# A change to a kernel

A Trainium2 kernel in raw Bass. Each change is traced through the code before it is run; then its result is given, and at the end why.

## The inputs

From the reference program:

~~~python
kernel_name = 'mk_sandwich_d1_jaxref_r4_f09347'
_drawn_inputs = setup_inputs
def setup_inputs(seed: int=0):
    np.random.seed(seed)
    _w = jnp.asarray
    def _L0_attn_setup():
        import jax, jax.numpy as jnp
        import numpy as np
        B, L, D, H = (4, 1024, 512, 16)
        HD = D // H
        EPS = 1e-09
        def phi(x):
            return jax.nn.elu(x) + 1.0
        key = jax.random.key(seed)
        k1, k2, k3 = jax.random.split(key, 3)
        x = jax.random.normal(k1, (B, L, D), dtype=jnp.float32)
        W_qkv = jax.random.normal(k2, (3 * D, D), dtype=jnp.float32) * D ** (-0.5)
        W_out = jax.random.normal(k3, (D, D), dtype=jnp.float32) * D ** (-0.5)
        return {'x': x, 'W_qkv': W_qkv, 'W_out': W_out}
    _L0_attn_in = _L0_attn_setup()
    def _L0_ffn_setup():
        import jax, jax.numpy as jnp
        import numpy as np
        GROUP_SIZE = 64
        def ternary_quant(w_fp32, g=GROUP_SIZE):
            w = w_fp32.astype(jnp.bfloat16)
            w_g = w.reshape(-1, g)
            scale = jnp.clip(jnp.mean(jnp.abs(w_g), axis=-1, keepdims=True), 1e-08, None)
            q = jnp.clip(jnp.round(w_g / scale), -1, 1)
            w_hat = (q * scale).reshape(w.shape)
            return w + jax.lax.stop_gradient(w_hat - w)
        def rms_norm(x):
            eps = jnp.finfo(x.dtype).eps.astype(jnp.float32)
            xf = x.astype(jnp.float32)
            inv = jax.lax.rsqrt(jnp.mean(xf * xf, axis=-1, keepdims=True) + eps)
            return (xf * inv).astype(x.dtype)
        key = jax.random.key(seed)
        k1, k2, k3 = jax.random.split(key, 3)
        B, S, D = (2, 512, 512)
        H = 4 * D
        x = jax.random.normal(k1, (B, S, D), dtype=jnp.float32).astype(jnp.bfloat16)
        w_gate_up = jax.random.normal(k2, (2 * H, D), dtype=jnp.float32) * 0.02
        w_proj = jax.random.normal(k3, (D, H), dtype=jnp.float32) * 0.02
        return {'x': x, 'w_gate_up': w_gate_up, 'w_proj': w_proj}
    _L0_ffn_in = _L0_ffn_setup()
    _d = {'L0_attn_x': _L0_attn_in['x'], 'L0_attn_W_qkv': _L0_attn_in['W_qkv'], 'L0_attn_W_out': _L0_attn_in['W_out'], 'L0_ffn_w_gate_up': _L0_ffn_in['w_gate_up'], 'L0_ffn_w_proj': _L0_ffn_in['w_proj']}
    _x0 = _d['L0_attn_x']
    _d['L0_attn_x'] = jax.random.normal(jax.random.fold_in(jax.random.key(seed), 1), (4, 1024, 512), dtype=_x0.dtype)
    del _x0
    return _d
def setup_inputs(seed=0):
    import zlib
    import numpy as np
    out = dict(_drawn_inputs(seed))
    spreads = {}
    factors = {}
    for name, (base, spread) in spreads.items():
        noise = np.random.default_rng([zlib.crc32(name.encode()), seed]).standard_normal(out[name].shape)
        drawn = base * np.exp(spread * noise) if base else spread * noise
        out[name] = jnp.asarray(drawn.astype(out[name].dtype))
    for name, factor in factors.items():
        out[name] = (out[name] * factor).astype(out[name].dtype)
    return out
~~~

## The kernel

This version passes the check below. Parts that the changes do not touch are left out, as marked.

~~~python
from contextlib import ExitStack
import concourse.bass as bass
from concourse import mybir
F32 = mybir.dt.float32
F32R = mybir.dt.float32r
BF16 = mybir.dt.bfloat16
FP16 = mybir.dt.float16
ALU = mybir.AluOpType
ACT = mybir.ActivationFunctionType
AX_X = mybir.AxisListType.X
P = 128
# ... lines 12 to 23 stand in the diff
    FF = w_proj.shape[1]
    KD = D // P
    N = 512
    NT = N // P
    NC = B * L // N
    NG = 3 * KD
    MT = FF // P
# ... lines 31 to 33 left out
    BEHIND = 4
# ... lines 35 to 38 left out
    with ctx:
# ... lines 40 to 42 left out
        def sb(name, shape, dt, offset=None):
            size = 1
            for n in shape[1:]:
                size *= n
            size *= 2 if dt in (BF16, FP16) else 4
            at = place["at"] if offset is None else offset
            if offset is None:
                place["at"] = at + (size + 31) // 32 * 32
                assert place["at"] <= limit, (name, place["at"], limit)
            return nc.alloc_sbuf_tensor_at(name, shape, dt, offset=at)
        def sem(name):
            return ctx.enter_context(nc.semaphore(name))
# ... lines 55 to 84 left out
        x3t_b = sb("x3t_b", [P, 2, KD, N], FP16)
        xnt_b = sb("xnt_b", [P, 2, KD, N], F32R, at_wproj)
        outt_b = sb("outt_b", [P, 2, KD, N], F32R, at_wproj + 2 * MT * D)
        x1_b = sb("x1_b", [P, NT, D], F32, at_sets + 4 * NT * D)
# ... lines 89 to 97 left out
        def hid_of(f, part, m):
            return hid_b[m][:, part] if f == 1 else hid[:, part, m % HR]
        def ht_of(f):
            return ht_b if f == 1 else ht
        def acc_of(f):
            return acc_b if f == 1 else acc
        ident_f = sb("ident_f", [P, P], F32)
        ident_b = sb("ident_b", [P, P], BF16)
        unit_b = sb("unit_b", [P, P], BF16)
        diag = sb("diag", [P, 2, P], BF16)
        row_max = sb("row_max", [P, MT, 2], F32)
        row_bound = sb("row_bound", [P, MT], F32)
        shrink = sb("shrink", [P, MT], F32)
        grow = sb("grow", [P, MT], F32)
        columns = sb("columns", [P, 2 + 2 * NT], F32)
        ones, mhalf = columns[:, 0:1], columns[:, 1:2]
# ... lines 114 to 128 left out
        BATCHES = [("gu", 0), ("gu", 1)]
        for i in range(MT // 2):
            BATCHES += [("gu", m) for m in (2 * i + 2, 2 * i + 3) if m < MT] + [("proj", i)]
        NBATCH = len(BATCHES)
        GU_AT = {m: BATCHES.index(("gu", m)) for m in range(MT)}
        PROJ_AT = {i: BATCHES.index(("proj", i)) for i in range(MT // 2)}
        TURNED = {0: [2], 1: [3], 2: [4], 3: [5]}
        for m in range(BEHIND, MT):
            n = TURNED[m - 1][-1] + 1
            TURNED[m] = [n, n + 1] if m % 2 == 0 else [n]
        assert TURNED[MT - 1] == [NBATCH - 1]
        QW = 2 * N
        QG = QW // GROUP
        RAW = 3
        PARTS = 1
# ... lines 144 to 150 stand in the diff
        RING_PLACES += [q_place(4 + i, at_outt + 4 * (2 + i) * QW) for i in range(2)]
        PLACES = [RING_PLACES[b % RING] for b in range(NBATCH)]
        ps = [ctx.enter_context(nc.psum_tensor(f"bank{b}", [P, N], F32)) for b in range(8)]
        setup_done = sem("setup_done")
        raw_a_in = [sem(f"raw_a_in{i}") for i in range(KD + 1)]
        raw_q_in = [sem(f"raw_q_in{i}") for i in range(RAW)]
# ... lines 157 to 161 left out
        q_scale = sem("q_scale")
        q_rec = sem("q_rec")
        q_y = sem("q_y")
        q_clip = sem("q_clip")
        q_tern = sem("q_tern")
        q_wh = sem("q_wh")
        q_diff = sem("q_diff")
# ... lines 169 to 174 stand in the diff
        q_out = sem("q_out")
        passed_pool, passed_dve = sem("passed_pool"), sem("passed_dve")
        x0_in = [sem(f"x0_in{t}") for t in range(NT)]
        x_loaded = sem("x_loaded")
        xres_loaded = sem("xres_loaded")
# ... lines 180 to 198 left out
        att_hi, att_lo = sem("att_hi"), sem("att_lo")
# ... lines 200 to 214 left out
        def at(per_chunk, c, i):
            return per_chunk * c + (i + 1)
        def ffn(f):
            return (FF_SECOND, 0) if f == 1 else (FF_MAIN, f - (f > 1))
# ... lines 219 to 234 left out
        def wait_group_read(eng, c, g):
            j, part = divmod(g, 3)
            if part == 2:
                eng.wait_ge(kv_done, at(KD, c, j))
            else:
                eng.wait_ge(phi_act, at(2 * KD, c, 2 * j + part))
        def weight_tiles(first, last):
            for r in range(first, last):
                bank = ps[4 + r if r < 4 else r % 4]
                if r < NG:
                    j, part = divmod(r, 3)
# ... lines 246 to 273 left out
        def _(sp):
# ... lines 275 to 280 left out
            def load_halves(first, last):
                for n in range(first, last):
                    if n >= RAW:
                        sp.wait_ge(q_wb, n - RAW + 1)
                    src = half_source(n // 2, n % 2)
                    dst = raw_q[:, n % RAW]
                    if len(src.shape) == 3:
                        dst = dst.rearrange("p (r e) -> p r e", e=P)
                    sp.dma_start(dst, src).then_inc(raw_q_in[n % RAW], 16)
            for t in range(NT):
                sp.dma_start(xn[:, t], x_ch[0][:, t]).then_inc(x0_in[t], 16)
            for i in range(KD + 1):
                load_raw(i)
            load_halves(0, RAW)
# ... lines 295 to 305 stand in the diff
            sp.wait_ge(t3_done, 2 * KD)
            sp.dma_start(xn[:], x_ch[2]).then_inc(x_loaded, 16)
            load_halves(26, 2 * NBATCH)
            sp.wait_ge(y_ready, NT)
# ... lines 310 to 324 left out
            def step(s, do):
# ... lines 326 to 328 left out
                if do.early:
                    sp.wait_ge(att_hi, KD * (s + 1))
                    sp.wait_ge(att_lo, KD * (s + 1))
# ... lines 332 to 338 left out
        def _(pe):
# ... lines 340 to 378 left out
            def group(s, g, start=False):
                j, part = divmod(g, 3)
# ... lines 381 to 388 left out
            def transpose_x1(f, wait_bank, tiles=range(KD), first_bank=0):
# ... lines 390 to 396 left out
            def gate_up_unit(bank, x, m, which):
                first_row = which * FF + m * P
                for n in range(2 * KD):
                    part, k = divmod(n, KD)
# ... lines 401 to 471 left out
            def project_att(s, t, bank=None):
                bank = ps[t] if bank is None else bank
                n = 0
                for part_o, w in ((0, wout_hi), (0, wout_lo), (1, wout_hi)):
                    for k in range(KD):
                        last = pe.matmul(bank[:], outt_of(s, part_o)[:, k, t * P:(t + 1) * P], w[:, k],
                                         start=(n == 0), stop=(n == 3 * KD - 1))
                        n += 1
                last.then_inc(out_done, 1)
# ... lines 481 to 500 left out
            def step(s, do):
# ... lines 502 to 517 left out
                for m in range(MT):
# ... lines 519 to 523 left out
                    if do.early and E_OUT <= m < E_OUT + NT:
                        t = m - E_OUT
                        if t == 0:
                            pe.wait_ge(q["h_done"], MT * c + E_OUT)
                            pe.wait_ge(att_hi, KD * (s + 1))
                            pe.wait_ge(att_lo, KD * (s + 1))
# ... lines 530 to 573 left out
            def attention_of_second():
                pe.wait_ge(xt_hi, 2 * KD)
                pe.wait_ge(xt_lo, 2 * KD)
                for g in range(NG):
# ... lines 578 to 581 left out
                    group(1, g, start=True)
                    if g == 6:
                        pe.wait_ge(att_hi, KD)
                        pe.wait_ge(att_lo, KD)
                        for t in range(NT):
# ... lines 587 to 597 stand in the diff
                        transpose_half(b, i)
                for m in range(BEHIND):
                    unit(0, m, 0)
# ... lines 601 to 606 stand in the diff
                    first, last = TURNED[m][0], TURNED[m][-1]
                    project(0, m - BEHIND)
                    unit(0, m, 0)
                    transpose_half(first, 0)
                    unit(0, m, 1)
                    if last > first:
                        transpose_half(first, 1)
                    unit(1, m - BEHIND, 0)
# ... lines 615 to 618 left out
                for m in range(MT, MT + BEHIND):
# ... lines 620 to 623 left out
                    if k == 0:
                        pe.wait_ge(q_out, 2 * NBATCH)
# ... lines 626 to 636 left out
            def attention_of_third():
# ... lines 638 to 669 left out
                pe.wait_ge(att_hi, 3 * KD)
                pe.wait_ge(att_lo, 3 * KD)
                for t in range(NT):
                    pe.wait_ge(fin_x, at(NT, 1, t))
                    project_att(2, t)
            def start():
                attention_of_first()
# ... lines 677 to 683 stand in the diff
        def _(act):
            def split_weights(first, last):
                for r, bank, hi, _, cols in weight_tiles(first, last):
                    act.wait_ge(wa_t, r + 1)
                    act.activation(hi[:, :, cols], bank[:].rearrange("p (k n) -> p k n", k=KD), ACT.Copy).then_inc(wa_hi, 1)
            def cast(b):
                wb = PLACES[b][0]
                if b >= RING:
                    act.wait_ge(q_t, 2 * (b - RING + 1))
# ... lines 693 to 696 left out
                for i in range(2):
                    n = 2 * b + i
                    act.wait_ge(raw_q_in[n % RAW], 16 * (n // RAW + 1))
                    act.activation(wb[:, i * N:(i + 1) * N], raw_q[:, n % RAW], ACT.Copy).then_inc(q_wb, 1)
            def put_half(b, i):
# ... lines 702 to 706 left out
                else:
                    if n == 0 and i == 0:
                        act.wait_ge(qkv_done, 2 * NG)
                    act.wait_ge(q_grow, n + 1)
                    act.activation(half_place(b, i), src, ACT.Copy,
                                   scale=grow[:, 2 * n + i:2 * n + i + 1]).then_inc(q_out, 1)
            def turn(b):
                kind, m = BATCHES[b]
                if kind == "gu":
                    act.wait_ge(q_shrink, m // 2 + 1)
                    if m >= 2:
                        act.wait_ge(q_t, 2 * (GU_AT[m - 2] + 1))
                    act.activation(diag[:, m % 2], unit_b[:], ACT.Copy, scale=shrink[:, m:m + 1]).then_inc(q_diag, 1)
            def turn_and_cast(b):
                if b + 2 < NBATCH:
                    turn(b + 2)
                if b + RING < NBATCH:
                    cast(b + RING)
            def split_x(c, tiles=range(KD), bank=lambda k: ps[k]):
                for k in tiles:
                    act.wait_ge(t1_done, at(KD, c, k))
                    act.activation(xnt_of(c)[:, 0, k], bank(k)[:], ACT.Copy).then_inc(xt_hi, 1)
            def features(s, j, start=False):
                tq, tk, tr, ts = sets_of(s)
                for part, (te, trl) in enumerate(((tq, tr), (tk, ts))):
# ... lines 732 to 738 left out
                    if part == 0 and not (start and s == 0 and j < 2):
                        act.wait_ge(att_lo, KD * s + j - 1)
                    act.activation(trl[:, j % 2], qkv_bank(start, g)[:], ACT.Relu).then_inc(relu_act, 1)
                    act.activation(te[:, j % 2], qkv_bank(start, g)[:], ACT.Exp).then_inc(phi_act, 1)
            def out_hi(s, j):
                act.wait_ge(att_out, at(KD, s, j))
                if j == 0 and s == 2:
                    act.wait_ge(FF_SECOND["pr_done"], MT // 2)
                if j == 0 and s == 3:
                    act.wait_ge(FF_SECOND["pr_done"], MT)
                if j == 0 and s > 3:
                    act.wait_ge(out_done, NT * s)
                act.activation(outt_of(s, 0)[:, j], sets_of(s)[2][:, j % 2], ACT.Copy).then_inc(att_hi, 1)
            def x3_hi(f, tiles=range(KD), first_bank=0, x=x3t):
                for i, k in enumerate(tiles):
                    act.wait_ge(t3_done, at(KD, f, k))
                    act.activation(x[:, 0, k], ps[first_bank + i][:], ACT.Copy).then_inc(x3t_hi, 1)
            def hidden_gate(s, m, single=MT):
# ... lines 757 to 767 left out
                act.activation(ht_of(f)[:, m % 2], pair_bank(f, m, 0, single)[:], ACT.Silu,
                               scale=1.0 / SCALE3).then_inc(q["silu_done"], 1)
            def hidden_hi(s, m):
# ... lines 771 to 773 left out
                if f == 1:
                    if m == 0:
                        act.wait_ge(att_lo, 2 * KD)
# ... lines 777 to 780 left out
                    if m == 3 * MT // 4:
                        act.wait_ge(q_t, 2 * NBATCH)
# ... lines 783 to 789 left out
                act.activation(hid_of(f, 0, m), ht_of(f)[:, m % 2], ACT.Copy).then_inc(q["h_hi"], 1)
            def hidden_square(s, m):
# ... lines 792 to 794 left out
                act.wait_ge(q["h_lo"], at(MT, c, m))
                if m == 0 and f > 1:
                    act.wait_ge(ss_done, f)
                act.activation(acc_of(f)[:] if m == 0 else h, h, ACT.Square, scale=grow[:, m:m + 1]).then_inc(q["sq_done"], 1)
# ... lines 799 to 802 left out
            def close(s, do):
                if do.next:
                    act.wait_ge(qkv_done, NG * (s + 1))
                    for k in range(KD):
                        act.wait_ge(t1_done, at(KD, s + 1, k))
                        act.activation(xnt[:, 0, k], ps[k][:], ACT.Copy).then_inc(xt_hi, 1)
            def step(s, do):
# ... lines 810 to 813 left out
                for m in range(MT):
                    hidden(s, m, do.single)
                    if do.early and E_OUT <= m < E_OUT + NT:
                        t = m - E_OUT
                        act.wait_ge(out_done, at(NT, s, t))
                        act.activation(o_last[:, t], ps[2 + t % 2][:], ACT.Copy).then_inc(o_kept, 1)
# ... lines 820 to 822 left out
                    if m in (3, 5) and do.att:
                        out_hi(s, 1 + m // 2)
                close(s, do)
            def start():
                split_weights(0, 4)
                split_x(0)
                split_weights(4, 4 * KD)
                features(0, 0, True), features(0, 1, True), split_x(1)
                out_hi(0, 0), features(0, 2, True), out_hi(0, 1), features(0, 3, True)
                cast(0), cast(1), out_hi(0, 2), features(1, 0, True)
# ... lines 833 to 841 stand in the diff
                    turn_and_cast(b), hidden_square(1, m)
                x3_hi(1, first_bank=4, x=x3t_b)
                for m in range(BEHIND, MT):
                    first, last, n = TURNED[m][0], TURNED[m][-1], m - BEHIND
                    hidden_gate(1, m), put_half(first, 0)
# ... lines 847 to 856 left out
                for m in range(MT, MT + BEHIND):
                    n = m - BEHIND
                    hidden_gate(2, n), hidden_square(2, n - 1), split_x(2, (m - MT,), lambda k: ps[3]), hidden_hi(2, n)
                hidden_square(2, MT - 1)
                features(2, 0, True), features(2, 1, True), out_hi(2, 0), features(2, 2, True)
                out_hi(2, 1), features(2, 3, True), out_hi(2, 2)
                act.wait_ge(qkv_done, 3 * NG)
                split_x(3, bank=lambda k: ps[4 + k])
                out_hi(2, 3)
            start()
# ... lines 867 to 875 stand in the diff
            def part(a, i):
                return a[:, i * QW // PARTS:(i + 1) * QW // PARTS].rearrange("p (g e) -> p g e", e=GROUP)
            def spread(a, i):
                groups = a[:, i * QG // PARTS:(i + 1) * QG // PARTS]
                return groups.unsqueeze(2).to_broadcast([P, QG // PARTS, GROUP])
            def divide(b):
# ... lines 882 to 888 stand in the diff
                for i in range(PARTS):
                    pool.tensor_tensor(part(yq, i), part(yq, i), spread(gsc[:, b % RING], i), ALU.mult).then_inc(q_wh, 1)
            def rstd(which, c):
                q = LN[which]
                pool.wait_ge(q["var_s"], 2 * (c + 1))
                pool.tensor_tensor(q["rstd"][:], q["var"][:], mhalf[:].to_broadcast([P, NT]), ALU.pow).then_inc(q["rstd_s"], 1)
                pool.wait_ge(q["rstd_s"], c + 1)
                pool.tensor_tensor(q["nb"][:], q["nm"][:], q["rstd"][:], ALU.mult).then_inc(q["nb_s"], 1)
                pool.wait_ge(q["nb_s"], c + 1)
                own_instruction(pool)
            def norm_x(c):
                rstd("1", c)
                for t in range(NT):
                    pool.tensor_scalar(xn[:, t], xn[:, t], LN["1"]["rstd"][:, t:t + 1], LN["1"]["nb"][:, t:t + 1],
                                       ALU.mult, ALU.add).then_inc(xn1_ready, 1)
            def numden(s, j):
# ... lines 905 to 908 left out
                pool.tensor_tensor(tk[:, d], tq[:, d], ts[:, d], ALU.mult).then_inc(den_mul, 1)
                pool.wait_ge(den_mul, at(KD, s, j))
                own_instruction(pool)
                pool.tensor_scalar(tk[:, d], tk[:, d], 1.0, EPS_ATT, ALU.mult, ALU.add).then_inc(den_ready, 1)
                pool.wait_ge(kvc_done, at(KD, s, j))
                pool.tensor_tensor(tq[:, d], tq[:, d], tr[:, d], ALU.mult).then_inc(num_ready, 1)
            def scale_back_and_divide(b):
# ... lines 916 to 922 stand in the diff
            def finish_x1_rows(f, x1=x1):
                for t in range(NT):
                    pool.wait_ge(ln2_x, at(NT, f, t))
                    own_instruction(pool)
                    pool.tensor_scalar(x1[:, t], x1[:, t], 1.0, LN["2"]["nb"][:, t:t + 1], ALU.mult, ALU.add).then_inc(x1_ready, 1)
            def norm_x1(s, x1=x1, early=False):
                f = s - 1
                rstd("3", f)
# ... lines 931 to 940 left out
                for t in range(NT):
                    pool.tensor_scalar(xn[:, t], x1[:, t], LN["3"]["rstd"][:, t:t + 1], LN["3"]["nb"][:, t:t + 1],
                                       ALU.mult, ALU.add).then_inc(xn3_ready, 1)
            def add_square(f, m):
                q, c = ffn(f)
                acc = acc_of(f)
                if m >= 1:
                    pool.wait_ge(q["sq_done"], at(MT, c, m))
                    if m > 1:
                        pool.wait_ge(q["acc_done"], (MT - 1) * c + m - 1)
                    pool.tensor_tensor(acc[:], acc[:], ht_of(f)[:, m % 2], ALU.add).then_inc(q["acc_done"], 1)
            def close(s, do):
# ... lines 953 to 965 left out
                for t in range(NT):
                    pool.wait_ge(fin_x, at(NT, f, t))
                    own_instruction(pool)
                    pool.tensor_scalar(y[:, t], x1_of[:, t], 1.0, LN["f"]["nb"][:, t:t + 1], ALU.mult, ALU.add).then_inc(y_ready, 1)
            def step(s, do):
                if do.att:
                    finish_x1(s - 1), numden(s, 0), norm_x1(s), numden(s, 1), numden(s, 2), numden(s, 3)
                for m in range(MT):
                    add_square(s - 1, m)
                    if m == 9 and do.next:
                        norm_x(s + 1)
                    if do.early and m == E_ADD:
                        finish_x1(s, x1_last)
                    if do.early and m == E_NORM:
                        norm_x1(s + 1, x1=x1_last, early=True)
# ... lines 981 to 1007 stand in the diff
            start()
            run_steps(pool, step)
        @block.vector
        def _(dve):
            def split_weights(first, last):
                for r, bank, hi, lo, cols in weight_tiles(first, last):
                    dve.wait_ge(wa_hi, r + 1)
                    dve.tensor_tensor(lo[:, :, cols], bank[:].rearrange("p (k n) -> p k n", k=KD),
                                      hi[:].bitcast(F32)[:, :, cols], ALU.subtract).then_inc(wa_lo, 1)
            def scale(b):
                if b < NBATCH:
                    scale_sums(b), scale_rest(b)
# ... lines 1020 to 1057 stand in the diff
                if b >= NBATCH:
                    return
                wb, yq = PLACES[b]
                dve.wait_ge(q_wh, PARTS * (b + 1))
                dve.tensor_tensor(yq[:], yq[:], wb[:], ALU.subtract).then_inc(q_diff, 1)
            def stats(which, c, src, wait):
# ... lines 1064 to 1072 left out
                dve.tensor_scalar(q["nm"][:], q["mv"][:, :, 0], -1.0, None, ALU.mult).then_inc(q["var_s"], 1)
                if which == "f":
                    dve.wait_ge(ss_read, c + 1)
                    dve.tensor_tensor(q["var"][:], q["mv"][:, :, 1], ss_eps[c == 1], ALU.add).then_inc(q["var_s"], 1)
                else:
                    eps = EPS_LN * (D // HEADS) if which == "2" else EPS_LN
                    scale = SCALE3 ** -2 if which == "3" else 1.0
                    dve.tensor_scalar(q["var"][:], q["mv"][:, :, 1], eps, scale, ALU.add, ALU.mult).then_inc(q["var_s"], 1)
# ... lines 1081 to 1091 left out
            def front_features(s, j):
                tq, tk, tr, ts = sets_of(s)
                d = j % 2
                dve.wait_ge(phi_act, at(2 * KD, s, 2 * j))
                dve.scalar_tensor_tensor(tq[:, d], tq[:, d], 1.0, tr[:, d], ALU.min, ALU.add).then_inc(phiq, 1)
                dve.wait_ge(phi_act, at(2 * KD, s, 2 * j + 1))
                dve.scalar_tensor_tensor(tk[:, d], tk[:, d], 1.0, ts[:, d], ALU.min, ALU.add).then_inc(phik, 1)
            def front_products(s, j, start=False):
                tq, tk, tr, ts = sets_of(s)
                d = j % 2
                dve.wait_ge(qkv_done, at(NG, s, 3 * j + 2))
                dve.wait_ge(phiq, at(KD, s, j))
                dve.wait_ge(phik, at(KD, s, j))
                dve.tensor_tensor(tr[:, d], tk[:, d], qkv_bank(start, 3 * j + 2)[:], ALU.mult).then_inc(kv_done, 1)
            def front_sums(s, j, odd):
# ... lines 1107 to 1112 left out
                dve.tensor_tensor_scan(ts[:, d], one, tk[:, d], carry[:, 1, j:j + 1] if odd else 0.0,
                                       ALU.mult, ALU.add).then_inc(kc_done, 1)
                dve.wait_ge(kv_done, at(KD, s, j))
                dve.tensor_tensor_scan(tr[:, d], one, tr[:, d], carry[:, 0, j:j + 1] if odd else 0.0,
                                       ALU.mult, ALU.add).then_inc(kvc_done, 1)
# ... lines 1118 to 1121 left out
            def back_reciprocal(s, j):
                tq, tk, tr, ts = sets_of(s)
                d = j % 2
                dve.wait_ge(den_ready, at(KD, s, j))
                dve.reciprocal(tk[:, d], tk[:, d]).then_inc(rec_done, 1)
            def back_output(s, j):
                tq, tk, tr, ts = sets_of(s)
                d = j % 2
                dve.wait_ge(num_ready, at(KD, s, j))
                dve.wait_ge(rec_done, at(KD, s, j))
                dve.wait_ge(carry_done, 2 * KD * s + 2 * (j + 1))
                dve.tensor_tensor(tr[:, d], tq[:, d], tk[:, d], ALU.mult).then_inc(att_out, 1)
            def back_lo(s, j):
                tq, tk, tr, ts = sets_of(s)
                d = j % 2
                dve.wait_ge(att_hi, at(KD, s, j))
                dve.tensor_tensor(outt_of(s, 1)[:, j], tr[:, d], outt_of(s, 0).bitcast(F32)[:, j], ALU.subtract).then_inc(att_lo, 1)
# ... lines 1139 to 1141 left out
            def stats_att(s, first_bank=0):
                stats("2", s, lambda t: ps[first_bank + t][:], lambda t: dve.wait_ge(out_done, at(NT, s, t)))
            def add_ln2(f, x1=x1, o=lambda t: ps[t][:]):
                dve.wait_ge(xres_loaded, 16 * (f + 1))
                dve.wait_ge(LN["2"]["rstd_s"], f + 1)
                for t in range(NT):
                    dve.scalar_tensor_tensor(x1[:, t], o(t), LN["2"]["rstd"][:, t:t + 1], x1[:, t],
                                             ALU.mult, ALU.add).then_inc(ln2_x, 1)
            def stats_x1(f, x1=x1):
                stats("3", f, lambda t: x1[:, t], lambda t: dve.wait_ge(x1_ready, at(NT, f, t)))
            def x3_lo(f, tiles=range(KD), first_bank=0, x=x3t):
                for i, k in enumerate(tiles):
                    dve.wait_ge(x3t_hi, at(KD, f, k))
                    dve.tensor_tensor(x[:, 1, k], ps[first_bank + i][:], x[:, 0, k], ALU.subtract).then_inc(x3t_lo, 1)
# ... lines 1156 to 1158 left out
            def hidden_value(f, m, single=MT):
                q, c = ffn(f)
                h = ht_of(f)[:, m % 2]
                dve.wait_ge(q["silu_done"], at(MT, c, m))
                dve.wait_ge(q["up_done"], at(MT, c, m))
                dve.tensor_tensor(h, h, pair_bank(f, m, 1, single)[:], ALU.mult).then_inc(q["h_done"], 1)
            def hidden_lo(f, m):
                q, c = ffn(f)
                dve.wait_ge(q["h_hi"], at(MT, c, m))
                dve.tensor_tensor(hid_of(f, 1, m), ht_of(f)[:, m % 2], hid_of(f, 0, m), ALU.subtract).then_inc(q["h_lo"], 1)
            def split_x(c, tiles=range(KD), bank=lambda k: ps[k]):
                x = xnt_of(c)
                for k in tiles:
                    dve.wait_ge(xt_hi, at(KD, c, k))
                    dve.tensor_tensor(x[:, 1, k], bank(k)[:], x[:].bitcast(F32)[:, 0, k], ALU.subtract).then_inc(xt_lo, 1)
            def read_square_sums(f):
                dve.wait_ge(ss_done, f + 1)
                dve.tensor_scalar(ss_eps[f == 1], ps[3][:, 0:NT], EPS_LN / FF,
                                  EPS_LN * EPS_RMS * SCALE_H ** 2, ALU.mult, ALU.add).then_inc(ss_read, 1)
            def add_final(f, x1=x1, first_bank=4):
                dve.wait_ge(LN["f"]["rstd_s"], f + 1)
                for t in range(NT):
                    dve.scalar_tensor_tensor(x1[:, t], ps[first_bank + t][:], LN["f"]["rstd"][:, t:t + 1], x1[:, t],
                                             ALU.mult, ALU.add).then_inc(fin_x, 1)
# ... lines 1183 to 1226 left out
            def tile(s, j):
                d = (s, j + 1) if j < KD - 1 else (s + 1, 0)
                back_reciprocal(s, j)
                front_features(*d), front_products(*d, True)
                back_output(s, j)
                front_sums(*d, d[0] % 2 == 1)
                back_lo(s, j)
            def start():
                stats_x(0)
                split_weights(0, 4)
# ... lines 1237 to 1271 stand in the diff
                        dve.wait_ge(FF_MAIN["pr_done"], MT)
                def before_second(t):
                    if t == 0:
# ... lines 1275 to 1281 stand in the diff
                        stats("f", 0, lambda t: ps[4 + t][:], before_first)
                add_final(0)
                front_features(2, 0), read_square_sums(1), front_products(2, 0, True), front_sums(2, 0, False)
                tile(2, 0), tile(2, 1), stats_x(3), tile(2, 2)
                split_x(3, bank=lambda k: ps[4 + k])
                stats("f", 1, lambda t: ps[t][:], before_second)
                back_reciprocal(2, 3)
                dve.wait_ge(back_x1, 16)
                add_final(1, first_bank=0)
# ... lines 1291 to 1314 left out
~~~

## The check

Each version is built for the chip and then run in the instruction-level simulator with its race detector on. The run must end, and the outputs must be finite and agree with the reference within bounds. A version can fail by a data race, a semaphore race, a deadlock, NaN or inf, wrong values, a read of memory that it has not written, or a refusal by the build. The simulator fills memory that was never written with NaN and refuses most reads of bytes that still belong to an earlier tile.

## Change 1, to the kernel above

~~~diff
--- before.py
+++ after.py
@@ -12,12 +12,12 @@
 EPS_LN = 1e-5
 EPS_ATT = 1e-9
 EPS_RMS = 2.0 ** -23
-ROUND = 1.5 * 2.0 ** 23
+GROUP = 64
+ROUND = 1.5 * 2.0 ** 23 / GROUP
 SCALE3 = 256.0
-UNIT = 2.0 ** -12
+UNIT = 2.0 ** -12 * GROUP ** 2
 SCALE_H = SCALE3 * UNIT
 LEADING_BIT = 2.0 ** 23 + 1.0
-GROUP = 64
 HEADS = 16
 def sandwich_kernel(nc, x_in, w_qkv, w_out, w_gu, w_proj, out):
     B, L, D = x_in.shape
@@ -144,7 +144,7 @@
         RING = 6
         raw_q = sb("raw_q", [P, RAW, N], F32)
         gsc = sb("gsc", [P, RING, QG], BF16)
-        grs = sb("grs", [P, RING, QG], F32)
+        grs = sb("grs", [P, RING, QG, 2], F32)
         def q_place(i, offset):
             return (sb(f"wb{i}", [P, QW], BF16, offset), sb(f"yq{i}", [P, QW], BF16, offset + 2 * QW))
         RING_PLACES = [q_place(i, at_xnt + 4 * i * QW) for i in range(4)]
@@ -169,6 +169,7 @@
         q_t = sem("q_t")
         q_max = sem("q_max")
         q_bound = sem("q_bound")
+        q_power = sem("q_power")
         q_shrink = sem("q_shrink")
         q_grow = sem("q_grow")
         q_diag = sem("q_diag")
@@ -295,11 +296,11 @@
             sp.wait_ge(t1_done, KD)
             sp.dma_start(xn[:], x_ch[1]).then_inc(x_loaded, 16)
             sp.dma_start(x1[:], x_ch[0]).then_inc(xres_loaded, 16)
-            load_halves(RAW, 12)
+            load_halves(RAW, 15)
             sp.wait_ge(att_hi, 2 * KD)
             sp.wait_ge(att_lo, 2 * KD)
             sp.dma_start(x1_b[:], x_ch[1]).then_inc(xres_loaded, 16)
-            load_halves(12, 22)
+            load_halves(15, 22)
             sp.wait_ge(x1_ready, 2 * NT)
             sp.dma_start(out_ch[1], x1_b[:]).then_inc(kept_x1, 16)
             load_halves(22, 26)
@@ -587,11 +588,6 @@
                             project_att(0, t)
                 pe.wait_ge(ln2_x, NT)
                 transpose_x1(0, lambda k: None)
-                pe.wait_ge(att_hi, 2 * KD)
-                pe.wait_ge(att_lo, 2 * KD)
-                for t in range(NT):
-                    wait_group_read(pe, 1, 8 + t)
-                    project_att(1, t, ps[4 + t])
             def feed_forward_of_both():
                 for b in (0, 1):
                     for i in range(2):
@@ -601,6 +597,12 @@
                     transpose_half(TURNED[m][0], 0)
                     unit(0, m, 1)
                     transpose_half(TURNED[m][0], 1)
+                    if m == 0:
+                        pe.wait_ge(att_hi, 2 * KD)
+                        pe.wait_ge(att_lo, 2 * KD)
+                        for t in range(NT):
+                            wait_group_read(pe, 1, 8 + t)
+                            project_att(1, t, ps[4 + t])
                 pe.wait_ge(ln2_x, 2 * NT)
                 transpose_x1(1, lambda k: None, first_bank=4)
                 for m in range(BEHIND, MT):
@@ -677,7 +679,7 @@
                 attention_of_second()
                 feed_forward_of_both()
                 attention_of_third()
-            pe.wait_ge(setup_done, 8)
+            pe.wait_ge(setup_done, 9)
             start()
             run_steps(pe, step)
         @block.scalar
@@ -833,9 +835,9 @@
                 cast(2), out_hi(0, 3), features(1, 1, True)
                 cast(3), out_hi(1, 0), features(1, 2, True)
                 cast(4), out_hi(1, 1), features(1, 3, True)
-                cast(5), out_hi(1, 2), x3_hi(0), out_hi(1, 3), turn(0), turn(1)
-                for b in (0, 1):
-                    put_half(b, 0), put_half(b, 1), turn_and_cast(b)
+                cast(5), turn(0), turn(1), out_hi(1, 2), x3_hi(0)
+                put_half(0, 0), put_half(0, 1), turn_and_cast(0), out_hi(1, 3)
+                put_half(1, 0), put_half(1, 1), turn_and_cast(1)
                 for m in range(BEHIND):
                     b = TURNED[m][0]
                     hidden_gate(1, m), put_half(b, 0), hidden_hi(1, m), put_half(b, 1)
@@ -867,9 +869,9 @@
             run_steps(act, step)
         @block.gpsimd
         def _(pool):
-            for n, (t, v) in enumerate(((ident_f, 0.0), (ident_b, 0.0), (unit_b, 0.0), (ones, 1.0), (mhalf, -0.5))):
+            for n, (t, v) in enumerate(((ident_f, 0.0), (ident_b, 0.0), (unit_b, 0.0), (ones, 1.0), (mhalf, -0.5), (grs, GROUP * 1e-8))):
                 pool.memset(t[:], v).then_inc(setup_done, 1)
-            pool.wait_ge(setup_done, 5)
+            pool.wait_ge(setup_done, 6)
             for t, v in ((ident_f, 1.0), (ident_b, 1.0), (unit_b, UNIT)):
                 pool.affine_select(out=t[:], in_=t[:], compare_op=ALU.not_equal, fill=v, base=0,
                                    pattern=[[-1, P]], channel_multiplier=1).then_inc(setup_done, 1)
@@ -882,7 +884,16 @@
                 wb, yq = PLACES[b]
                 pool.wait_ge(q_rec, b + 1)
                 for i in range(PARTS):
-                    pool.tensor_tensor(part(yq, i), part(wb, i), spread(grs[:, b % RING], i), ALU.mult).then_inc(q_y, 1)
+                    pool.tensor_tensor(part(yq, i), part(wb, i), spread(grs[:, b % RING, :, 0], i), ALU.mult).then_inc(q_y, 1)
+            def row_power(i):
+                pair = slice(2 * i, 2 * i + 2)
+                bound, power, rest = row_bound[:, pair], grow[:, pair], shrink[:, pair]
+                pool.wait_ge(q_bound, i + 1)
+                pool.tensor_scalar(power, bound, LEADING_BIT, None, ALU.mult).then_inc(q_power, 1)
+                pool.wait_ge(q_power, 2 * i + 1)
+                pool.tensor_tensor(rest, power, bound, ALU.subtract).then_inc(q_power, 1)
+                pool.wait_ge(q_power, 2 * i + 2)
+                pool.tensor_tensor(power, power, rest, ALU.subtract).then_inc(q_grow, 1)
             def scale_back(b):
                 yq = PLACES[b][1]
                 pool.wait_ge(q_tern, b + 1)
@@ -916,7 +927,15 @@
                 if b + 2 < NBATCH:
                     scale_back(b + 2)
                 if b + 4 < NBATCH:
-                    divide(b + 4)
+                    power_and_divide(b + 4)
+            def power_and_divide(b):
+                divide(b)
+                if BATCHES[b][0] == "gu" and BATCHES[b][1] % 2 == 1:
+                    row_power(BATCHES[b][1] // 2)
+            def hidden_lo(f, m):
+                q, c = ffn(f)
+                pool.wait_ge(q["h_hi"], at(MT, c, m))
+                pool.tensor_tensor(hid_of(f, 1, m), ht_of(f)[:, m % 2], hid_of(f, 0, m), ALU.subtract).then_inc(q["h_lo"], 1)
             def finish_x1(f, x1=x1):
                 rstd("2", f)
                 finish_x1_rows(f, x1)
@@ -981,27 +1000,33 @@
                 close(s, do)
             def start():
                 norm_x(0), numden(0, 0), norm_x(1), numden(0, 1), numden(0, 2), numden(0, 3)
-                numden(1, 0), numden(1, 1), finish_x1(0), numden(1, 2), norm_x1(1), numden(1, 3)
-                divide(0), divide(1), scale_back(0), divide(2), scale_back(1), divide(3)
-                scale_back(2), divide(4), rstd("2", 1), scale_back(3), divide(5), finish_x1_rows(1, x1_b)
+                numden(1, 0), divide(0), numden(1, 1), rstd("2", 0), finish_x1_rows(0)
+                divide(1), row_power(0), scale_back(0), norm_x1(1), numden(1, 2), divide(2), scale_back(1)
+                numden(1, 3), divide(3), row_power(1), scale_back(2), divide(4), scale_back(3), divide(5)
                 for m in range(BEHIND):
                     b = TURNED[m][0]
+                    scale_back(b + 2)
+                    if m == 0:
+                        rstd("2", 1)
                     if m == 1:
+                        finish_x1_rows(1, x1_b)
+                    if m == 2:
                         norm_x1(2, x1_b)
-                    scale_back(b + 2), divide(b + 4), add_square(0, m)
+                    power_and_divide(b + 4), add_square(0, m)
                 for m in range(BEHIND, MT):
-                    b = TURNED[m][0]
-                    scale_back_and_divide(b)
-                    add_square(0, m)
+                    b, n = TURNED[m][0], m - BEHIND
+                    scale_back_and_divide(b), hidden_lo(1, n), add_square(0, m)
                     if TURNED[m][-1] > b:
                         scale_back_and_divide(b + 1)
-                    add_square(1, m - BEHIND)
-                    if m == 11:
+                    if n > 0:
+                        add_square(1, n - 1)
+                    if m == MT - 1:
                         norm_x(2)
                 for m in range(MT - BEHIND, MT):
+                    hidden_lo(1, m), add_square(1, m - 1)
                     if m == MT - 1:
                         rstd("f", 0)
-                    add_square(1, m)
+                add_square(1, MT - 1)
                 close(1, Step(1))
                 numden(2, 0), numden(2, 1), norm_x(3), numden(2, 2), numden(2, 3)
                 close(2, Step(2))
@@ -1020,38 +1045,35 @@
             def scale_sums(b):
                 if b < NBATCH:
                     dve.wait_ge(q_wb, 2 * (b + 1))
-                    dve.tensor_reduce(grs[:, b % RING], PLACES[b][0][:].rearrange("p (g e) -> p g e", e=GROUP), AX_X, ALU.add,
+                    dve.tensor_reduce(grs[:, b % RING, :, 0], PLACES[b][0][:].rearrange("p (g e) -> p g e", e=GROUP), AX_X, ALU.add,
                                       apply_absolute_value=True).then_inc(q_sum, 1)
             def scale_rest(b):
                 if b >= NBATCH:
                     return
-                sums, scales = grs[:, b % RING], gsc[:, b % RING]
+                scales = gsc[:, b % RING]
                 dve.wait_ge(q_sum, b + 1)
-                dve.tensor_scalar(scales, sums, 1.0 / GROUP, 1e-8, ALU.mult, ALU.max).then_inc(q_scale, 1)
+                dve.tensor_reduce(scales, grs[:, b % RING], AX_X, ALU.max).then_inc(q_scale, 1)
                 dve.wait_ge(q_scale, b + 1)
-                dve.reciprocal(sums, scales).then_inc(q_rec, 1)
+                dve.reciprocal(grs[:, b % RING, :, 0], scales).then_inc(q_rec, 1)
                 kind, m = BATCHES[b]
                 if kind == "gu":
                     dve.tensor_reduce(row_max[:, m], scales.rearrange("p (h g) -> p h g", h=2), AX_X, ALU.max).then_inc(q_max, 1)
                     if m % 2 == 1:
-                        row_scales(m // 2)
-            def row_scales(i):
+                        dve.wait_ge(q_max, m + 1)
+                        dve.tensor_reduce(row_bound[:, m - 1:m + 1], row_max[:, m - 1:m + 1], AX_X, ALU.mult).then_inc(q_bound, 1)
+            def row_shrink(i):
                 pair = slice(2 * i, 2 * i + 2)
-                bound, power, rest = row_bound[:, pair], grow[:, pair], shrink[:, pair]
-                dve.wait_ge(q_max, 2 * (i + 1))
-                dve.tensor_tensor(bound, row_max[:, pair, 0], row_max[:, pair, 1], ALU.mult).then_inc(q_bound, 1)
-                dve.wait_ge(q_bound, 2 * i + 1)
-                dve.scalar_tensor_tensor(rest, bound, LEADING_BIT, bound, ALU.mult, ALU.subtract).then_inc(q_bound, 1)
-                dve.wait_ge(q_bound, 2 * i + 2)
-                dve.scalar_tensor_tensor(power, bound, LEADING_BIT, rest, ALU.mult, ALU.subtract).then_inc(q_grow, 1)
                 dve.wait_ge(q_grow, i + 1)
-                dve.reciprocal(rest, power).then_inc(q_shrink, 1)
+                dve.reciprocal(shrink[:, pair], grow[:, pair]).then_inc(q_shrink, 1)
+            def shrink_turned(b):
+                if b < NBATCH and BATCHES[b][0] == "gu" and BATCHES[b][1] % 2 == 1:
+                    row_shrink(BATCHES[b][1] // 2)
             def ternary(b):
                 if b >= NBATCH:
                     return
                 y = PLACES[b][1][:]
                 dve.wait_ge(q_y, PARTS * (b + 1))
-                dve.tensor_scalar(y, y, 1.0, -1.0, ALU.min, ALU.max).then_inc(q_clip, 1)
+                dve.tensor_scalar(y, y, 1.0 / GROUP, -1.0 / GROUP, ALU.min, ALU.max).then_inc(q_clip, 1)
                 dve.wait_ge(q_clip, b + 1)
                 dve.tensor_scalar(y, y, ROUND, ROUND, ALU.add, ALU.subtract).then_inc(q_tern, 1)
             def diff(b):
@@ -1237,35 +1259,34 @@
                 split_x(0)
                 split_weights(4, 4 * KD)
                 front(0, 0, False, True), stats_x(1)
-                tile(0, 0), split_x(1), tile(0, 1), tile(0, 2), tile(0, 3), tile(1, 0)
+                tile(0, 0), split_x(1), tile(0, 1), tile(0, 2), tile(0, 3)
+                scale(0), tile(1, 0), scale(1)
                 stats_att(0)
-                back_reciprocal(1, 1), add_ln2(0), front_features(1, 2), front_products(1, 2, True)
-                back_output(1, 1), front_sums(1, 2, True), back_lo(1, 1)
+                back_reciprocal(1, 1), front_features(1, 2), front_products(1, 2, True), ternary(0)
+                back_output(1, 1), front_sums(1, 2, True)
+                add_ln2(0), back_lo(1, 1), row_shrink(0)
                 stats_x1(0)
-                tile(1, 2)
-                back_reciprocal(1, 3), back_output(1, 3), x3_lo(0), back_lo(1, 3)
-                scale(0), scale(1), ternary(0), scale(2), ternary(1), diff(0), scale(3), ternary(2), diff(1)
-                stats_att(1, 4)
-                scale(4), ternary(3), diff(2)
-                add_ln2(1, x1_b, lambda t: ps[4 + t][:])
-                scale(5)
+                scale(2), tile(1, 2), ternary(1), diff(0), scale(3)
+                back_reciprocal(1, 3), x3_lo(0), back_output(1, 3), row_shrink(1), ternary(2), back_lo(1, 3)
+                diff(1), scale(4), ternary(3), diff(2), scale(5)
                 for m in range(BEHIND):
                     b = TURNED[m][0]
                     hidden_value(0, m), diff(b + 1), hidden_lo(0, m), ternary(b + 2)
                     if m == 0:
+                        stats_att(1, 4)
+                    if m == 1:
+                        add_ln2(1, x1_b, lambda t: ps[4 + t][:])
+                    if m == 2:
                         stats_x1(1, x1_b)
-                    if m == BEHIND - 1:
-                        x3_lo(1, first_bank=4, x=x3t_b)
-                    scale(b + 4)
+                    shrink_turned(b + 3), scale(b + 4)
+                x3_lo(1, first_bank=4, x=x3t_b)
                 for m in range(BEHIND, MT):
                     n, b = m - BEHIND, TURNED[m][0]
-                    twice = TURNED[m][-1] > b
                     hidden_value(0, m), diff(b + 1), hidden_lo(0, m), ternary(b + 2)
-                    if twice:
-                        scale(b + 4), hidden_value(1, n), diff(b + 2), hidden_lo(1, n), ternary(b + 3), scale(b + 5)
-                    else:
-                        hidden_value(1, n), scale_sums(b + 4), hidden_lo(1, n), scale_rest(b + 4)
-                    if m == 9:
+                    shrink_turned(b + 3), scale(b + 4), hidden_value(1, n)
+                    if TURNED[m][-1] > b:
+                        diff(b + 2), ternary(b + 3), shrink_turned(b + 4), scale(b + 5)
+                    if m == MT - 2:
                         stats_x(2)
                 def before_first(t):
                     if t == 0:
@@ -1275,7 +1296,7 @@
                         dve.wait_ge(FF_SECOND["pr_done"], MT)
                 for m in range(MT, MT + BEHIND):
                     n = m - BEHIND
-                    hidden_value(1, n), split_x(2, (m - MT,), lambda k: ps[3]), hidden_lo(1, n)
+                    hidden_value(1, n), split_x(2, (m - MT,), lambda k: ps[3])
                     if m == MT + 1:
                         read_square_sums(0)
                     if m == MT + 2:
~~~

### Trace

1. The hunks in order:
   - Constants: `GROUP` moves up. `ROUND` is divided by 64, and `UNIT` is multiplied by 4096, so `SCALE_H` is too.
   - `grs` becomes `[P, RING, QG, 2]`, and semaphore `q_power` is new.
   - SP: the load split moves from 12 to 15.
   - PE: the second chunk's `project_att` (banks 4..7) moves into trip m == 0. PE's setup wait goes from 8 to 9.
   - ACT: `turn(0), turn(1)` come before `out_hi(1, 2)`, and `out_hi(1, 3)` goes behind batch 0's `put_half`.
   - Pool: a sixth memset, `row_power`, `power_and_divide`, `hidden_lo(1, ...)` and a new order.
   - DVE: reduce-based scales and bounds, `row_shrink`, the clip at 1/64 and a new order.

2. Arithmetic of the quantiser. Scales are now max(sum, 64e-8), 64 times the old mean. The power-of-two factor leaves the bf16 rounding unchanged. y = w/(64·scale), clipped at ±1/64. `ROUND` = 1.5·2^17 has ulp 2^-6, so the rounding grid is 1/64. Multiplying by `gsc` restores q·scale.

3. Row factors. Each row maximum is 64 times larger, so bound and `grow` are 4096 times larger and `shrink` is 4096 times smaller. `UNIT` = 1, so `diag` is unchanged. `hidden_square` and the projection weights carry 4096 more, and `SCALE_H` in `read_square_sums` has the same factor, so the final norm cancels it. `row_power` computes fl(bound·LB), minus bound, and the difference: the same roundings as the old fused pair.

4. Operands. The max reduce writes bf16 from an fp32 pair. A maximum accumulates no sum. The mult reduce takes `[P, 2, 2]` to `[P, 2]` in fp32. The Trainium skill does not say whether a builder check objects to either. `row_power` and Pool's `hidden_lo` touch SBUF only, so the rule against PSUM on that engine is kept. `grs` grows by 6·16·4 = 384 bytes.

5. Is `grs[..., 1]` written before its first read? The memset increments `setup_done`. Pool's selects follow `wait_ge(setup_done, 6)`, and PE waits for 9. DVE reaches `scale(0)` after tiles that consumed PE results, so the order is transitive. The count is 6 + 3 = 9.

6. Slot reuse. `scale(b)` writes `grs[b % 6]` and `gsc[b % 6]`. DVE has by then passed `ternary(b - 6)` (waits `q_y`) and `diff(b - 6)` (waits `q_wh`). For scale(6) in trip 0, both waits for batch 0 are already passed.

7. Opening cycle, first part. ACT `turn(0)` wants `q_shrink` 1, from `row_shrink(0)`, which wants `q_grow` 1. Pool reaches `row_power(0)` after numden(1, 1), `rstd("2", 0)` and `finish_x1_rows(0)`. That last one wants `ln2_x`, and DVE issues `add_ln2(0)` before `row_shrink(0)`. DVE's `back_lo(1, 1)` wants `out_hi(1, 1)`, which ACT issues before the turns. No cycle.

8. Opening cycle, second part. `out_hi(1, 3)` now follows `turn_and_cast(0)`. turn(2) wants `q_shrink` 2, and DVE's `row_shrink(1)` stands before `back_lo(1, 3)`. `row_power(1)` wants `q_bound` 2 from scale(3), also earlier. cast(6) wants halves 12 and 13, and SP now loads through 14 before waiting for `att_lo` 8. Half 14 wants `q_wb` 12, which is cast(5). The old limit of 12 would have hung here; 15 prevents it. Half 15 serves cast(7), after `out_hi(1, 3)`.

9. First trips:
   - m = 0, b = 2: DVE runs hidden_value(0, 0), diff(3), hidden_lo, ternary(4), `stats_att(1, 4)`, scale(6). Pool runs scale_back(4), `rstd("2", 1)`, power_and_divide(6). PE issues the four projections without needing any of Pool's trip.
   - m = 1: `add_ln2(1)` precedes shrink_turned(6), whose power came in trip 0. Pool's rows then satisfy SP's `x1_ready` 8.
   - Half 22 is first needed by cast(11) at m = 3, so SP's stop before it is harmless.

10. Middle trip, m = 4, b = 6, n = 0. Pool runs scale_back(8), divide(10), hidden_lo(1, 0), add_square(0, 4), then the pair for b = 7. DVE runs ternary(8), shrink_turned(9), scale(10), hidden_value(1, 0), diff(8), ternary(9). turn(8) and turn(9) need the power of batch 9, made by Pool at m = 3. Pool's scale_back(9) wants ternary(9), which is behind hidden_value(1, 0) and needs only the gate and up results. Odd-row batches beyond 3 are 6, 9, 12 and so on, and each falls on b + 3. `q_grow` thus counts each pair once, in order.

11. Moved `hidden_lo(1, ...)`. It waits for `h_hi`, and ACT's square waits for `h_lo`. Pool's `add_square(1, n-1)` follows hidden_lo(1, n). The printed tail has ACT run square(n-1) before hi(n), so both are met. Trips n = 0..11 add up to square 10, the tail trips add 11..14, and the last call adds 15. `rstd("f", 0)` wants sums from chunk 0 only. ACT's middle-loop order (lines 847 to 856) is left out.

12. What did the removed PE block also guard? The old wait for `att_lo` 8 stood before `transpose_half(0, 0)`. DVE ran `x3_lo(0)`, which reads banks 0..3, before `back_lo(1, 3)`, so that wait also covered those reads. Now PE goes from `transpose_x1(0)` straight to transpose_half(0, 0). diff(0) precedes `x3_lo(0)` on DVE, so `q_diff` alone would not order the pair. ACT's reads are similar: put_half(0) follows the transpose. The bank and waits of `transpose_half` lie in the left-out lines 340 to 378. If it uses banks 0..3 without an `x3t_lo` wait, a PSUM race follows; no printed line settles it.

13. Banks 4..7. `wait_group_read(pe, 1, 8 + t)` moves with the block and covers groups 8..11. `transpose_x1(1, first_bank=4)` still waits for `ln2_x` 8. `outt_b` is read later than before. The gate/up half places are not printed. `put_half` to the projection weights shares `xnt_b`, guarded by `qkv_done` 2·NG.

14. In the printed opening, `xres_loaded` has two DMA increments. The second is issued after `att_lo` 8, which DVE reaches after passing its wait for 16, so the two cannot mix.

15. Weighing. Arithmetic, counters and the three traced stretches close. The riskiest new access is PE's transpose_half(0, 0) against DVE's read of banks 0..3 in `x3_lo(0)`; its closing line would be in an unseen part. The riskiest printed one, cast(6) before `out_hi(1, 3)`, is closed by `load_halves(RAW, 15)`. The forecast is a pass, with a data race as the main alternative.

Verdict before the run: it passes the check (chance of passing: 66 in 100).

### Result

The version passed the check.

## Why change 1 passed

A near version deadlocked:

~~~text
DeadlockException: Deadlock detected!
simulate(): machine quiescent with 28 timeline(s) still parked — deadlock:
  core 0 I-10097: parked on SemWait { wait: SyncWait { sync_type: semaphore, id: 174, ant_name: Some("att_hi"), wait_mode: sem_ge_imm, wait_value: Some(8), wait_reg: None }, receive_overhead_ns: 7 }
  core 0 I-176: parked on SemWait { wait: SyncWait { sync_type: semaphore, id: 174, ant_name: Some("att_hi"), wait_mode: sem_ge_imm, wait_value: Some(8), wait_reg: None }, receive_overhead_ns: 0 }
[cut]
~~~

From that version to this one:

~~~diff
--- before.py
+++ after.py
@@ -297,9 +297,9 @@
             sp.dma_start(xn[:], x_ch[1]).then_inc(x_loaded, 16)
             sp.dma_start(x1[:], x_ch[0]).then_inc(xres_loaded, 16)
-            load_halves(RAW, 12)
+            load_halves(RAW, 15)
             sp.wait_ge(att_hi, 2 * KD)
             sp.wait_ge(att_lo, 2 * KD)
             sp.dma_start(x1_b[:], x_ch[1]).then_inc(xres_loaded, 16)
-            load_halves(12, 22)
+            load_halves(15, 22)
             sp.wait_ge(x1_ready, 2 * NT)
             sp.dma_start(out_ch[1], x1_b[:]).then_inc(kept_x1, 16)
~~~

The change moves `out_hi(1, 3)` behind `turn_and_cast(0)` on ACT, and that call contains `cast(6)`. `cast(6)` reads halves 12 and 13, and its wait for half 12 is `raw_q_in[0]` at 16·(12 // 3 + 1) = 80. SP issues those loads in order with its other work, so they must stand before SP's `sp.wait_ge(att_hi, 2 * KD)`. The eighth increment of `att_hi` is `out_hi(1, 3)` itself.

With `load_halves(RAW, 12)` SP stops after half 11. ACT waits in `cast(6)` for half 12, SP waits for `att_hi` 8, and neither can advance. The near version's message shows two waits on `att_hi` for 8. They are likely SP's wait and DVE's wait in `back_lo(1, 3)`, behind which `diff(1)` stands. The ACT wait is not in the part of the message that is printed.

`load_halves(RAW, 15)` puts halves 12, 13 and 14 ahead of that wait. They need `q_wb` 10, 11 and 12, which casts 0 to 5 supply before `cast(6)`. Half 15 is first needed by `cast(7)`, which follows `out_hi(1, 3)`. The kernel before the change was safe with 12, because there `out_hi(1, 3)` stood ahead of `turn_and_cast(0)`. The deciding rule comes from the code: an in-order stream must not wait for a signal whose producer needs a later item of that stream.

On a chip. No chip run of this version is shown, and a pass in the simulator leaves that open.

The trace in hindsight. The forecast was right. Step 8 decided it: it named the cycle of `cast(6)`, `out_hi(1, 3)` and SP's wait, and the new limit that breaks it. The recounts agree. Step 12 rested on the bank and waits of `transpose_half`, which are left out; the run reported no race there under the simulator's detector. Steps 11 and 13 also left ACT's middle loop and the half places open, and the run met no deadlock or race in them. Step 4's doubt about the two reduces is settled as far as the build goes: it accepted them.

To carry over. When an engine's signal is moved behind work that consumes streamed loads, count the last load that work needs and check that the loading queue issues it before its own wait on that signal.
